# A change to a kernel

A Trainium2 kernel in Tile. Each change is traced through the code before it is run; then its result is given, and at the end why.

## The inputs

From the reference program:

~~~python
kernel_name = 'mk_seq_preln_d1_jaxref_r4_85541d'
_drawn_inputs = setup_inputs
def setup_inputs(seed: int=0):
    np.random.seed(seed)
    _w = jnp.asarray
    def _L0_attn_setup():
        import jax, jax.numpy as jnp
        import numpy as np
        B, T, D, H = (64, 128, 256, 256)
        key = jax.random.key(seed)
        k1, k2, k3 = jax.random.split(key, 3)
        scale = 0.02
        return {'x': jax.random.normal(k1, (B, T, D), dtype=jnp.float32), 'Wi': jax.random.normal(k2, (H, D), dtype=jnp.float32) * scale, 'bi': jnp.zeros((H,), dtype=jnp.float32), 'Wh': jax.random.normal(k3, (H, H), dtype=jnp.float32) * scale, 'bh': jnp.zeros((H,), dtype=jnp.float32)}
    _L0_attn_in = _L0_attn_setup()
    def _L0_ffn_setup():
        import jax, jax.numpy as jnp
        import numpy as np
        B, T, D = (4, 512, 256)
        H, DH, E, SEL = (8, 64, 5, 2)
        def _topk_mask(logits, k):
            _, idx = jax.lax.top_k(logits, k)
            return jnp.sum(jax.nn.one_hot(idx, logits.shape[-1], dtype=logits.dtype), axis=-2)
        key = jax.random.key(seed)
        ks = jax.random.split(key, 7)
        s = 0.02
        x = jax.random.normal(ks[0], (B, T, D), dtype=jnp.float32)
        Wq = jax.random.normal(ks[1], (D, H * DH), dtype=jnp.float32) * s
        Wk = jax.random.normal(ks[2], (D, H * DH), dtype=jnp.float32) * s
        Ws = jax.random.normal(ks[3], (D, H * E), dtype=jnp.float32) * s
        Wd = jax.random.normal(ks[4], (D, H * E), dtype=jnp.float32) * s
        Wv = jax.random.normal(ks[5], (E, D, DH), dtype=jnp.float32) * s
        Wo = jax.random.normal(ks[6], (E, DH, D), dtype=jnp.float32) * s
        return {'x': x, 'Wq': Wq, 'Wk': Wk, 'Ws': Ws, 'Wd': Wd, 'Wv': Wv, 'Wo': Wo}
    _L0_ffn_in = _L0_ffn_setup()
    _d = {'L0_attn_x': _L0_attn_in['x'], 'L0_attn_Wi': _L0_attn_in['Wi'], 'L0_attn_bi': _L0_attn_in['bi'], 'L0_attn_Wh': _L0_attn_in['Wh'], 'L0_attn_bh': _L0_attn_in['bh'], 'L0_ffn_Wq': _L0_ffn_in['Wq'], 'L0_ffn_Wk': _L0_ffn_in['Wk'], 'L0_ffn_Ws': _L0_ffn_in['Ws'], 'L0_ffn_Wd': _L0_ffn_in['Wd'], 'L0_ffn_Wv': _L0_ffn_in['Wv'], 'L0_ffn_Wo': _L0_ffn_in['Wo']}
    _x0 = _d['L0_attn_x']
    _d['L0_attn_x'] = jax.random.normal(jax.random.fold_in(jax.random.key(seed), 1), (2, 2048, 256), dtype=_x0.dtype)
    del _x0
    return _d
def setup_inputs(seed=0):
    import zlib
    import numpy as np
    out = dict(_drawn_inputs(seed))
    spreads = {'L0_attn_bi': (0.0, 0.1), 'L0_attn_bh': (0.0, 0.1)}
    factors = {'L0_ffn_Wq': 8.0,
     'L0_ffn_Wk': 8.0,
     'L0_ffn_Ws': 7.448,
     'L0_ffn_Wd': 5.795,
     'L0_ffn_Wv': 2.752,
     'L0_ffn_Wo': 2.773}
    for name, (base, spread) in spreads.items():
        noise = np.random.default_rng([zlib.crc32(name.encode()), seed]).standard_normal(out[name].shape)
        drawn = base * np.exp(spread * noise) if base else spread * noise
        out[name] = jnp.asarray(drawn.astype(out[name].dtype))
    for name, factor in factors.items():
        out[name] = (out[name] * factor).astype(out[name].dtype)
    return out
~~~

## The kernel

This version passes the check below.

~~~python
from contextlib import ExitStack
import concourse.bass as bass
import concourse.tile as tile
from concourse import mybir
from concourse.masks import make_identity
from concourse._compat import with_exitstack
F32 = mybir.dt.float32
I32 = mybir.dt.int32
AF = mybir.ActivationFunctionType
ALU = mybir.AluOpType
AX = mybir.AxisListType
P = 128
EPS = 1e-5
PSUM = bass.MemoryType.PSUM
@with_exitstack
def rnn_then_switchhead_kernel(
    ctx: ExitStack,
    tc: tile.TileContext,
    x: bass.AP,
    WiT: bass.AP,
    bi: bass.AP,
    WhT: bass.AP,
    bh: bass.AP,
    Wq: bass.AP,
    Wk: bass.AP,
    Ws: bass.AP,
    Wd: bass.AP,
    Wv: bass.AP,
    Wo: bass.AP,
    out: bass.AP,
):
    nc = tc.nc
    B, T, D = x.shape
    E, _, DH = Wv.shape
    H = Wq.shape[1] // DH
    KC = D // P
    NCH = T // P
    NP = H // 2
    QB = 512
    NQ = T // QB
    QS = QB // P
    ED = E * DH
    HE = H * E
    SCALE = float(DH) ** -0.5
    const = ctx.enter_context(tc.tile_pool(name="const", bufs=1))
    keep = ctx.enter_context(tc.tile_pool(name="keep", bufs=1))
    rw = ctx.enter_context(ExitStack())
    rconst = rw.enter_context(tc.tile_pool(name="rconst", bufs=1))
    xt = []
    for c in range(NCH):
        t = rconst.tile([P, B, D], F32, tag=f"x{c}", name=f"x{c}")
        xt.append(t)
    dram = ctx.enter_context(tc.tile_pool(name="dram", bufs=1, space=bass.MemoryType.DRAM))
    x1d = dram.tile([NCH, P, B, D], F32, name="x1d")
    xvd = dram.tile([B, NCH // 4, P, 4, DH, E], F32, name="xvd")
    def load_x(c):
        nc.sync.dma_start(
            out=xt[c], in_=x.rearrange("b (n s) d -> s n b d", s=NCH)[c]
        )
    load_x(0)
    wi = rconst.tile([P, KC, D], F32, name="wi")
    wh = rconst.tile([P, KC, D], F32, name="wh")
    bias = rconst.tile([P, 2, KC], F32, name="bias")
    bsum = rconst.tile([P, KC], F32, name="bsum")
    nc.scalar.dma_start(out=wi, in_=WiT.rearrange("(c p) h -> p c h", p=P))
    nc.scalar.dma_start(out=wh, in_=WhT.rearrange("(c p) h -> p c h", p=P))
    with nc.allow_non_contiguous_dma(reason="two columns of biases"):
        nc.scalar.dma_start(out=bias[:, 0, :], in_=bi.rearrange("(c p) -> p c", p=P))
        nc.scalar.dma_start(out=bias[:, 1, :], in_=bh.rearrange("(c p) -> p c", p=P))
    nc.vector.tensor_tensor(bsum, bias[:, 0, :], bias[:, 1, :], ALU.add)
    ident = const.tile([P, P], F32, name="ident")
    make_identity(nc, ident)
    for c in range(1, NCH):
        load_x(c)
    wsd = const.tile([P, KC, 2 * HE], F32, name="wsd")
    nc.scalar.dma_start(out=wsd[:, :, 0:HE], in_=Ws.rearrange("(c p) g -> p c g", p=P))
    nc.scalar.dma_start(out=wsd[:, :, HE:], in_=Wd.rearrange("(c p) g -> p c g", p=P))
    wq = const.tile([P, KC, H * DH], F32, name="wq")
    wk = const.tile([P, KC, H * DH], F32, name="wk")
    wv = const.tile([P, KC, E, DH], F32, name="wv")
    wo = const.tile([P, (ED + P - 1) // P, D], F32, name="wo")
    nc.sync.dma_start(out=wq, in_=Wq.rearrange("(c p) h -> p c h", p=P))
    nc.sync.dma_start(out=wk, in_=Wk.rearrange("(c p) h -> p c h", p=P))
    for kc in range(KC):
        nc.sync.dma_start(
            out=wv[:, kc], in_=Wv[:, kc * P : (kc + 1) * P, :].rearrange("e p k -> p e k")
        )
    wo_rows = Wo.rearrange("e k d -> (e k) d")
    o_chunks = [(i, min(P, ED - i)) for i in range(0, ED, P)]
    nc.vector.memset(wo[:, len(o_chunks) - 1, :], 0.0)
    for i, (r0, n) in enumerate(o_chunks):
        nc.sync.dma_start(out=wo[0:n, i, :], in_=wo_rows[r0 : r0 + n, :])
    ones32 = const.tile([P, 32], F32, name="ones32")
    nc.vector.memset(ones32, 1.0)
    ramp = const.tile([P, E], F32, name="ramp")
    for e in range(E):
        nc.vector.memset(ramp[:, e : e + 1], float(e))
    xn2T = keep.tile([P, KC, B, T], F32, name="xn2T")
    gates_all = keep.tile([P, NCH, B, 2 * HE], F32, name="gates_all")
    def stats(pool, mv, src, nm):
        st = pool.tile([P, 6], F32, tag="ln_st", name=f"st{nm}")
        nc.vector.bn_stats(st, src)
        nc.vector.bn_aggr(mv, st)
    def guess(pool, mv, n, nm):
        neg = pool.tile([P, n], F32, tag=f"ln_m{n}", name=f"m{nm}")
        nc.vector.tensor_scalar(neg, mv[:, :, 0], -1.0, None, ALU.mult)
        v = pool.tile([P, n], F32, tag=f"ln_v{n}", name=f"v{nm}")
        nc.vector.tensor_scalar(v, mv[:, :, 1], EPS, None, ALU.add)
        half = pool.tile([P, n], I32, tag=f"ln_i{n}", name=f"i{nm}")
        nc.vector.tensor_scalar(half, v.bitcast(I32), 1, None, ALU.logical_shift_right)
        y = pool.tile([P, n], I32, tag=f"ln_y{n}", name=f"y{nm}")
        nc.vector.tensor_scalar(y, half, -1.0, float(0x5F3759DF), ALU.mult, ALU.add)
        return neg, v, y.bitcast(F32)
    def newton(pool, v, y, n, steps, nm):
        for k in steps:
            a = pool.tile([P, n], F32, tag=f"ln_a{n}", name=f"a{nm}_{k}")
            nc.vector.scalar_tensor_tensor(a, y, -0.5, y, ALU.mult, ALU.mult)
            h = pool.tile([P, n], F32, tag=f"ln_h{n}", name=f"h{nm}_{k}")
            nc.vector.tensor_tensor(h, a, v, ALU.mult)
            z = pool.tile([P, n], F32, tag=f"ln_z{n}", name=f"z{nm}_{k}")
            nc.vector.scalar_tensor_tensor(z, h, 1.5, y, ALU.add, ALU.mult)
            y = z
        return y
    def scales(pool, mv, n, nm):
        neg, v, y = guess(pool, mv, n, nm)
        return neg, newton(pool, v, y, n, range(4), nm)
    def normalize(dst, src, neg, y, k, eng=nc.gpsimd):
        eng.tensor_scalar(
            dst, src, neg[:, k : k + 1], y[:, k : k + 1], ALU.add, ALU.mult
        )
    def choose(pool, b, c0, n, half, nm, logits):
        gl = gates_all[:, c0 : c0 + n, b, half * HE : (half + 1) * HE]
        g = gl.rearrange("p c (h e) -> p c h e", e=E)
        nc.scalar.copy(logits, gl)
        g0 = logits.rearrange("p c (h e) -> p c h e", e=E)
        rank = pool.tile([P, n, H, E], F32, tag="rank", bufs=1, name=f"rank{nm}")
        nc.scalar.copy(
            rank.rearrange("p c h e -> p (c h) e"),
            ramp.unsqueeze(1).to_broadcast([P, n * H, E]),
        )
        if not half:
            sg = pool.tile([P, n, HE], F32, tag="sg", bufs=1, name=f"sg{nm}")
            nc.scalar.activation(sg, gl, AF.Tanh, scale=0.5)
        later = []
        for d in range(1, E):
            a = pool.tile([P, n, H, E - d], F32, tag=f"later{d}", bufs=1, name=f"lt{nm}_{d}")
            nc.vector.tensor_tensor(a, g0[:, :, :, d:E], g[:, :, :, 0 : E - d], ALU.is_gt)
            later.append(a)
        def count(d):
            lo, hi = rank[:, :, :, 0 : E - d], rank[:, :, :, d:E]
            nc.gpsimd.tensor_tensor(lo, lo, later[d - 1], ALU.add)
            nc.gpsimd.tensor_tensor(hi, hi, later[d - 1], ALU.subtract)
        def take():
            rank_ = rank.rearrange("p c h e -> p c (h e)")
            if half:
                nc.gpsimd.tensor_scalar(gl, rank_, 1.5, None, ALU.is_lt)
                return
            nc.gpsimd.tensor_scalar(sg, sg, 0.5, 0.5, ALU.mult, ALU.add)
            nc.gpsimd.tensor_scalar(rank_, rank_, 1.5, None, ALU.is_lt)
            nc.gpsimd.tensor_tensor(gl, rank_, sg, ALU.mult)
        return [lambda d=d: count(d) for d in range(1, E)] + [take]
    S = NCH
    NS = P
    rst = rw.enter_context(tc.tile_pool(name="rst", bufs=1))
    xi = rst.tile([P, KC, S, B, NS], F32, name="xi")
    hs = rst.tile([P, KC, S, B, NS], F32, name="hs")
    ends = rst.tile([P, KC, B, NS + 1], F32, name="ends")
    ones = rst.tile([P, 1], F32, name="ones")
    nc.vector.memset(ends, 0.0)
    nc.vector.memset(ones, 1.0)
    with tc.tile_pool(name="prep", bufs=3) as pp, tc.tile_pool(
        name="lna", bufs=3
    ) as lnp, tc.tile_pool(name="ps_xi", bufs=4, space=PSUM) as ps_xi, tc.tile_pool(
        name="ps_t", bufs=3, space=PSUM
    ) as ps_t:
        c0 = 0
        for n in (1, 1, 2, 4, 4, 4):
            mv = pp.tile([P, n * B, 2], F32, tag=f"mv{n}", name=f"mva{c0}")
            for c in range(c0, c0 + n):
                for b in range(B):
                    stats(lnp, mv[:, (c - c0) * B + b, :], xt[c][:, b, :], f"a{c}_{b}")
            neg, y = scales(lnp, mv, n * B, f"a{c0}")
            for c in range(c0, c0 + n):
                xn = pp.tile([P, B, D], F32, tag="xn", name=f"xn{c}")
                for b in range(B):
                    normalize(xn[:, b, :], xt[c][:, b, :], neg, y, (c - c0) * B + b)
                tp = ps_t.tile([P, KC, B, P], F32, tag="tp", name=f"tpa{c}")
                for kc in range(KC):
                    for b in range(B):
                        nc.tensor.transpose(
                            tp[:, kc, b, :], xn[:, b, kc * P : (kc + 1) * P], ident
                        )
                xnT = pp.tile([P, KC, B, P], F32, tag="xnT", name=f"xnT{c}")
                nc.scalar.copy(xnT, tp)
                for mc in range(KC):
                    px = ps_xi.tile([P, B, P], F32, tag="px", name=f"px{c}_{mc}")
                    for kc in range(KC):
                        nc.tensor.matmul(
                            px.rearrange("p b n -> p (b n)"),
                            lhsT=wi[:, kc, mc * P : (mc + 1) * P],
                            rhs=xnT[:, kc].rearrange("p b n -> p (b n)"),
                            start=kc == 0,
                            stop=kc == KC - 1,
                        )
                    nc.scalar.activation(
                        xi[:, mc, c], px, AF.Identity, bias=bsum[:, mc : mc + 1]
                    )
            c0 += n
    TOL = 4 * 2.0**-23
    with tc.tile_pool(name="step", bufs=3) as sp, tc.tile_pool(
        name="ps_h", bufs=1, space=PSUM
    ) as ps_h, tc.tile_pool(name="ps_c", bufs=1, space=PSUM) as ps_c:
        def run(nm, from_zero, keep_states):
            prev = None if from_zero else (lambda kc, b: ends[:, kc, b, 0:NS])
            for s in range(S):
                dst = {}
                if keep_states:
                    h = hs[:, :, s]
                elif s == S - 1:
                    h = ends[:, :, :, 1:]
                else:
                    h = sp.tile([P, KC, B, NS], F32, tag="h", name=f"h{nm}_{s}")
                for b in range(B):
                    if prev is None:
                        for mc in range(KC):
                            nc.scalar.activation(h[:, mc, b, :], xi[:, mc, s, b, :], AF.Tanh)
                        continue
                    ph = [
                        ps_h.tile([P, NS], F32, tag=f"ph{b}_{mc}", name=f"ph{nm}_{s}_{b}_{mc}")
                        for mc in range(KC)
                    ]
                    pre = sp.tile([P, KC, NS], F32, tag=f"pre{b}", name=f"pre{nm}_{s}_{b}")
                    for mc in range(KC):
                        for kc in range(KC):
                            nc.tensor.matmul(
                                ph[mc],
                                lhsT=wh[:, kc, mc * P : (mc + 1) * P],
                                rhs=prev(kc, b),
                                start=kc == 0,
                                stop=kc == KC - 1,
                            )
                        nc.vector.tensor_tensor(
                            pre[:, mc, :], ph[mc], xi[:, mc, s, b, :], ALU.add
                        )
                        nc.scalar.activation(h[:, mc, b, :], pre[:, mc, :], AF.Tanh)
                prev = lambda kc, b, h=h: h[:, kc, b, :]
        run("a", True, False)
        run("b", False, True)
        N = KC * B * NS
        off = sp.tile([P, KC, B, NS], F32, tag="off", bufs=1, name="off")
        nc.vector.tensor_tensor(off, hs[:, :, S - 1], ends[:, :, :, 1:], ALU.subtract)
        good = sp.tile([P, KC, B, NS], F32, tag="good", bufs=1, name="good")
        nc.vector.tensor_scalar(good, off, TOL, None, ALU.is_le)
        nc.vector.scalar_tensor_tensor(good, off, -TOL, good, ALU.is_ge, ALU.mult)
        count = sp.tile([P, 1], F32, tag="count", bufs=1, name="count")
        nc.vector.tensor_reduce(count, good.rearrange("p c b n -> p (c b n)"), AX.X, ALU.add)
        pc = ps_c.tile([1, 1], F32, tag="pc", name="pc")
        nc.tensor.matmul(pc, lhsT=count, rhs=ones, start=True, stop=True)
        again = sp.tile([1, 1], I32, tag="again", bufs=1, name="again")
        nc.vector.tensor_scalar(again, pc, float(P * N) - 0.5, None, ALU.is_lt)
        flag = nc.values_load(again[0:1, 0:1], min_val=0, max_val=1)
        with tc.If(flag > 0):
            with tc.For_i(0, NS - 2, 1):
                nc.vector.tensor_copy(ends[:, :, :, 1:], hs[:, :, S - 1])
                run("c", False, True)
    with tc.tile_pool(name="rnn", bufs=2) as rp, tc.tile_pool(
        name="ln", bufs=2
    ) as lnp, tc.tile_pool(name="ps_tb", bufs=2, space=PSUM) as ps_t, tc.tile_pool(
        name="ps_tc", bufs=2, space=PSUM
    ) as ps_c, tc.tile_pool(name="ps_g", bufs=2, space=PSUM) as ps_g, tc.tile_pool(
        name="ps_x", bufs=2, space=PSUM
    ) as ps_x:
        GC = NCH // 2
        for g in range(2):
            mv = rp.tile([P, GC, 2], F32, tag="mv", name=f"mvb{g}")
            for k in range(GC):
                c = g * GC + k
                tp = ps_t.tile([P, B, KC, P], F32, tag="tp", name=f"tpb{c}")
                for b in range(B):
                    for kc in range(KC):
                        nc.tensor.transpose(tp[:, b, kc, :], hs[:, kc, c, b, :], ident)
                nc.vector.tensor_tensor(
                    xt[c], xt[c], tp.rearrange("p b c d -> p b (c d)"), ALU.add
                )
                nc.sync.dma_start(out=x1d[c], in_=xt[c])
                stats(lnp, mv[:, k, :], xt[c][:, 0, :], f"b{c}")
            neg, y = scales(lnp, mv, GC, f"b{g}")
            for k in range(0, GC, 2):
                c = g * GC + k
                xn = rp.tile([P, 2, D], F32, tag="xn2", name=f"xn2_{c}")
                tp = ps_c.tile([P, KC, 2, P], F32, tag="tc", name=f"tpc{c}")
                for o in range(2):
                    eng = nc.vector if o else nc.gpsimd
                    normalize(xn[:, o, :], xt[c + o][:, 0, :], neg, y, k + o, eng)
                    for kc in range(KC):
                        nc.tensor.transpose(
                            tp[:, kc, o, :], xn[:, o, kc * P : (kc + 1) * P], ident
                        )
                nc.scalar.copy(
                    xn2T[:, :, 0, c * P : (c + 2) * P], tp.rearrange("p k o n -> p k (o n)")
                )
                if k % 4 == 0:
                    pg = ps_g.tile([P, 4, 2 * HE], F32, tag="pg", name=f"pg{c}")
                for o in range(2):
                    for kc in range(KC):
                        nc.tensor.matmul(
                            pg[:, k % 4 + o, :],
                            lhsT=xn2T[:, kc, 0, (c + o) * P : (c + o + 1) * P],
                            rhs=wsd[:, kc, :],
                            start=kc == 0,
                            stop=kc == KC - 1,
                        )
                if k % 4 == 2:
                    nc.scalar.copy(gates_all[:, c - 2 : c + 2, 0, :], pg)
            for k in range(GC):
                c = g * GC + k
                px = ps_x.tile([P, E, DH], F32, tag="px", name=f"pxv{c}")
                for kc in range(KC):
                    nc.tensor.matmul(
                        px.rearrange("p e k -> p (e k)"),
                        lhsT=xn2T[:, kc, 0, c * P : (c + 1) * P],
                        rhs=wv[:, kc].rearrange("p e k -> p (e k)"),
                        start=kc == 0,
                        stop=kc == KC - 1,
                    )
                xw = rp.tile([P, DH, E], F32, tag="xw", name=f"xwv{c}")
                if k % 2:
                    nc.vector.tensor_copy(xw, px.rearrange("p e k -> p k e"))
                else:
                    nc.scalar.copy(xw, px.rearrange("p e k -> p k e"))
                nc.sync.dma_start(out=xvd[0, c // 4, :, c % 4], in_=xw)
    rw.close()
    U_T = NCH // 4
    LAG = U_T + 2
    RING = 2 * (LAG + 1) + 2
    big = ctx.enter_context(tc.tile_pool(name="big", bufs=1))
    ap = ctx.enter_context(tc.tile_pool(name="attn", bufs=2))
    ps_s = ctx.enter_context(tc.tile_pool(name="ps_s", bufs=2, space=PSUM))
    ps_o = ctx.enter_context(tc.tile_pool(name="ps_o", bufs=1, space=PSUM))
    ps_m = ctx.enter_context(tc.tile_pool(name="ps_m", bufs=2, space=PSUM))
    def misc(shape, nm):
        return ps_m.tile(shape, F32, tag="m", name=nm)
    heads = [(b, h) for b in range(B) for h in range(H)]
    units = [(i, n) for i in range(len(heads)) for n in range(NQ)]
    NT = len(units) * U_T
    k_of, v_of, q_of, xq_of, y_of = {}, {}, {}, {}, {}
    ring, m_of, mm_of, mx_of, top_of, o_of, den_of = {}, {}, {}, {}, {}, {}, {}
    HC = NCH // 2
    def keys(i, part):
        b, h = heads[i]
        if part == 0:
            k_of[i] = ap.tile([P, HC, P], F32, tag="k", name=f"k{i}")
        pk = misc([P, HC // 2, P], f"pk{i}_{part}")
        c0 = part * HC
        xc = xn2T[:, :, b, :].rearrange("p k (c o n) -> p k c o n", o=2, n=P)
        for kc in range(KC):
            for o in range(2):
                for g in range(0, DH, 32):
                    at_col = o * DH + g
                    nc.tensor.matmul(
                        pk[at_col : at_col + 32],
                        lhsT=wk[:, kc, h * DH + g : h * DH + g + 32],
                        rhs=xc[:, kc, c0 // 2 : (c0 + HC) // 2, o, :],
                        start=kc == 0,
                        stop=kc == KC - 1,
                        tile_position=(0, at_col),
                    )
        nc.scalar.copy(k_of[i][:, c0 // 2 : (c0 + HC) // 2, :], pk)
    def queries(i, part):
        b, h = heads[i]
        pq = misc([P, QB], f"pq{i}_{part}")
        for kc in range(KC):
            for o in range(2):
                n = 2 * part + o
                for g in range(0, DH, 32):
                    at_col = o * DH + g
                    nc.tensor.matmul(
                        pq[at_col : at_col + 32, :],
                        lhsT=wq[:, kc, h * DH + g : h * DH + g + 32],
                        rhs=xn2T[:, kc, b, n * QB : (n + 1) * QB],
                        start=kc == 0,
                        stop=kc == KC - 1,
                        tile_position=(0, at_col),
                    )
        q = ap.tile([P, QB], F32, tag="q", name=f"q{i}_{part}")
        qs = ap.tile([P, QB], F32, tag="qs", name=f"qs{i}_{part}")
        nc.scalar.mul(q, pq, SCALE)
        nc.sync.dma_start(out=qs[0:DH, :], in_=q[DH:P, :])
        nc.sync.dma_start(out=qs[DH:P, :], in_=q[0:DH, :])
        q_of[i, 2 * part] = (q, qs)
        q_of[i, 2 * part + 1] = (qs, q)
    def experts(b, c):
        pv = misc([P, E, DH], f"pv{b}_{c}")
        for kc in range(KC):
            nc.tensor.matmul(
                pv.rearrange("p e k -> p (e k)"),
                lhsT=xn2T[:, kc, b, c * P : (c + 1) * P],
                rhs=wv[:, kc].rearrange("p e k -> p (e k)"),
                start=kc == 0,
                stop=kc == KC - 1,
            )
        xw = ap.tile([P, DH, E], F32, tag="xw", name=f"xw{b}_{c}")
        nc.scalar.copy(xw, pv.rearrange("p e k -> p k e"))
        nc.sync.dma_start(out=xvd[b, c // 4, :, c % 4], in_=xw)
    def fetch(i, part):
        xq = ap.tile([P, 4, DH, E], F32, tag="xq", bufs=1, name=f"xq{i}_{part}")
        nc.sync.dma_start(out=xq, in_=xvd[heads[i][0], part])
        xq_of[i, part] = xq
    def mix(i, part):
        b, h = heads[i]
        if part == 0:
            v_of[i] = ap.tile([P, NCH, DH], F32, tag="v", name=f"v{i}")
        w = gates_all[:, 4 * part : 4 * part + 4, b, h * E : (h + 1) * E]
        wp = misc([P, 4, E], f"wp{i}_{part}")
        nc.vector.tensor_copy(wp, w)
        pr = ap.tile([P, 4, DH, E], F32, tag="pr", bufs=1, name=f"pr{i}_{part}")
        nc.vector.tensor_tensor(
            pr, xq_of.pop((i, part)), wp.unsqueeze(2).to_broadcast([P, 4, DH, E]), ALU.mult
        )
        xq_of["p", i, part] = pr
    def mix_sum(i, part):
        pr = xq_of.pop(("p", i, part))
        nc.vector.tensor_reduce(v_of[i][:, 4 * part : 4 * part + 4, :], pr, AX.X, ALU.add)
    def scores(t):
        i, n = units[t // HC]
        c = t % HC
        ss = ps_s.tile([P, 2, QB], F32, tag="s", name=f"s{t}")
        for o in range(2):
            half = slice(o * DH, (o + 1) * DH)
            nc.tensor.matmul(
                ss[:, o, :],
                lhsT=k_of[i][half, c, :],
                rhs=q_of[i, n][o][half, :],
                start=True,
                stop=True,
            )
        return ss
    def stage(t, ss):
        p = ap.tile([P, 2, QB], F32, tag="p", bufs=RING, name=f"p{t}")
        nc.scalar.copy(p, ss)
        ring[t] = p
    def largest(t, ss):
        u, c = t // HC, t % HC
        if c == 0:
            return
        if c == 1:
            m_of[u] = ap.tile([P, 2, QB], F32, tag="mx", bufs=1, name=f"m{u}")
        m = m_of[u]
        if c < HC - 1:
            nc.vector.tensor_tensor(m, ss, ring[t - 1] if c == 1 else m, ALU.max)
            return
        half = misc([P, QB], f"mh{u}")
        nc.vector.tensor_tensor(half, ss[:, 0, :], m[:, 0, :], ALU.max)
        nc.vector.tensor_tensor(m[:, 1, :], ss[:, 1, :], m[:, 1, :], ALU.max)
        mm_of[u] = ap.tile([P, QB], F32, tag="mm", bufs=1, name=f"mm{u}")
        nc.vector.tensor_tensor(mm_of[u], half, m[:, 1, :], ALU.max)
        m_of.pop(u)
    def turn_max(u):
        pm = misc([P, QS, P], f"pm{u}")
        mm = mm_of.pop(u)
        for s in range(QS):
            nc.tensor.transpose(pm[:, s, :], mm[:, s * P : (s + 1) * P], ident)
        mx_of[u] = (pm, ap.tile([P, QS], F32, tag="mq", name=f"mq{u}"))
    def reduce_max(u):
        pm, mq = mx_of[u]
        nc.vector.tensor_reduce(mq, pm, AX.X, ALU.max)
    def spread_max(u):
        _, mq = mx_of.pop(u)
        if u == len(units) - 1:
            pt = ps_s.tile([P, 2, QB], F32, tag="s", name=f"pt{u}")[:, 0, :]
            pt = pt.rearrange("p (s q) -> p s q", q=P)
        else:
            pt = misc([P, QS, P], f"pt{u}")
        for s in range(QS):
            nc.tensor.transpose(pt[:, s, :], mq[:, s : s + 1].to_broadcast([P, P]), ident)
        pt = pt.rearrange("p s q -> p (s q)")
        top_of[u] = (pt, ap.tile([P, QB], F32, tag="top", name=f"top{u}"))
        nc.scalar.copy(top_of[u][1], pt)
    def subtract(t):
        u, c = t // HC, t % HC
        p = ring[t]
        last = u == len(units) - 1 and c % 2 == 0
        eng, top = (nc.vector, top_of[u][0]) if c == 0 or last else (nc.gpsimd, top_of[u][1])
        eng.tensor_tensor(p, p, top.unsqueeze(1).to_broadcast([P, 2, QB]), ALU.subtract)
    def exponential(t):
        nc.scalar.activation(ring[t], ring[t], AF.Exp)
    def products(t):
        u, c = t // HC, t % HC
        i, _ = units[u]
        if c == 0:
            o_of[u] = ps_o.tile([P, QB], F32, tag="o", name=f"o{u}")
        for o in range(2):
            for g in range(0, DH, 32):
                at_col = o * DH + g
                nc.tensor.matmul(
                    o_of[u][at_col : at_col + 32, :],
                    lhsT=v_of[i][:, 2 * c + o, g : g + 32],
                    rhs=ring[t][:, o, :],
                    start=c == 0,
                    stop=c == HC - 1,
                    tile_position=(0, at_col),
                )
    def sums(t):
        u, c = t // HC, t % HC
        if c == 0:
            den_of[u] = ps_o.tile([P, QB], F32, tag="d", name=f"d{u}")
        for g in range(4):
            nc.tensor.matmul(
                den_of[u][32 * g : 32 * (g + 1), :],
                lhsT=ones32,
                rhs=ring[t + g // 2][:, g % 2, :],
                start=c == 0,
                stop=c == HC - 2,
                tile_position=(0, 32 * g),
            )
        ring.pop(t)
        ring.pop(t + 1)
    def take(u):
        o, d = o_of.pop(u), den_of.pop(u)
        os = ap.tile([P, QB], F32, tag="os", bufs=1, name=f"os{u}")
        nc.scalar.copy(os[0:DH, :], o[0:DH, :])
        nc.scalar.copy(os[DH:P, :], d[DH:P, :])
        nc.vector.tensor_tensor(os[0:DH, :], o[DH:P, :], os[0:DH, :], ALU.add)
        nc.vector.tensor_tensor(os[DH:P, :], d[0:DH, :], os[DH:P, :], ALU.add)
        o_of["s", u] = os
    def weigh(u):
        i, n = units[u]
        b, h = heads[i]
        os = o_of.pop(("s", u))
        po = misc([P, QS, P], f"po{u}")
        for s in range(QS):
            nc.tensor.transpose(po[:, s, :], os[:, s * P : (s + 1) * P], ident)
        den = ap.tile([P, QS], F32, tag="den", name=f"den{u}")
        nc.vector.tensor_reduce(
            den, po.rearrange("p s (g r) -> p s g r", r=32)[:, :, 2:4, 0], AX.X, ALU.add
        )
        rec = po[:, :, DH + 1 : DH + 2]
        nc.vector.reciprocal(rec, den.unsqueeze(2))
        mask = gates_all[:, n * QS : (n + 1) * QS, b, HE + h * E : HE + (h + 1) * E]
        mr = ap.tile([P, QS, E], F32, tag="mr", name=f"mr{u}")
        nc.vector.tensor_tensor(mr, rec.to_broadcast([P, QS, E]), mask, ALU.mult)
        return po, mr
    def masked(dst, po, mr, s, n):
        nc.vector.tensor_tensor(
            dst,
            po[:, s : s + n, 0:DH].unsqueeze(2).to_broadcast([P, n, E, DH]),
            mr[:, s : s + n].unsqueeze(3).to_broadcast([P, n, E, DH]),
            ALU.mult,
        )
    def close(u):
        i, n = units[u]
        b, h = heads[i]
        po, mr = weigh(u)
        if h == 0:
            y_of[b, n] = ap.tile([P, QS, E, DH], F32, tag="y", bufs=NQ, name=f"y{b}_{n}")
        y = y_of[b, n]
        pr = y if h == 0 else ap.tile([P, QS, E, DH], F32, tag="pro", bufs=1, name=f"pro{u}")
        masked(pr, po, mr, 0, QS)
        o_of["p", u] = (y, pr)
    def close_last(u):
        i, n = units[u]
        b, _ = heads[i]
        po, mr = weigh(u)
        y = y_of[b, n]
        pr = ap.tile([P, QS, E, DH], F32, tag="pro", bufs=1, name=f"pro{u}")
        for s in range(QS):
            masked(pr[:, s : s + 1], po, mr, s, 1)
            nc.vector.tensor_tensor(y[:, s], y[:, s], pr[:, s], ALU.add)
    def gather(u):
        y, pr = o_of.pop(("p", u))
        if y is not pr:
            nc.gpsimd.tensor_tensor(y, y, pr, ALU.add)
    yT_of = {}
    yT_all = [big.tile([P, len(o_chunks), P], F32, name=f"yT{k}") for k in range(2)]
    for yT in yT_all:
        nc.gpsimd.memset(yT[:, len(o_chunks) - 1, :], 0.0)
    def turn_out(b, c):
        yf = y_of[b, c // QS][:, c % QS].rearrange("p e k -> p (e k)")
        py = misc([P, len(o_chunks), P], f"py{b}_{c}")
        for k, (r0, m) in enumerate(o_chunks):
            nc.tensor.transpose(py[0:m, k, :], yf[:, r0 : r0 + m], ident)
        yT = yT_all[c % 2]
        full = sum(m == P for _, m in o_chunks)
        nc.scalar.copy(yT[:, 0:full, :], py[:, 0:full, :])
        for k, (r0, m) in enumerate(o_chunks):
            if m < P:
                nc.scalar.copy(yT[0:m, k, :], py[0:m, k, :])
        z = ap.tile([P, D], F32, tag="z", name=f"z{b}_{c}")
        nc.sync.dma_start(out=z, in_=x1d[c, :, b, :])
        yT_of[b, c] = (yT, z)
    def project_out(b, c):
        yT, z = yT_of.pop((b, c))
        pz = misc([P, D], f"pz{b}_{c}")
        for k, (r0, m) in enumerate(o_chunks):
            nc.tensor.matmul(
                pz,
                lhsT=yT[:, k, :],
                rhs=wo[:, k, :],
                start=k == 0,
                stop=k == len(o_chunks) - 1,
            )
        nc.vector.tensor_tensor(z, pz, z, ALU.add)
        nc.sync.dma_start(out=out[b].rearrange("(n s) d -> s n d", s=NCH)[c], in_=z)
    late = {}
    def load_late(b, c):
        late["x", c] = ap.tile([P, D], F32, tag="xl", name=f"xl{b}_{c}_{len(late)}")
        nc.sync.dma_start(out=late["x", c], in_=x1d[c, :, b, :])
    def stats_late(b, c):
        if c == 0:
            late["mv"] = ap.tile([P, NCH, 2], F32, tag="mvl", bufs=1, name=f"mvl{b}")
        stats(ap, late["mv"][:, c, :], late["x", c], f"l{b}_{c}")
    def scales_late(b, part):
        if part == 0:
            late["n"], late["v"], y = guess(ap, late["mv"], NCH, f"l{b}")
        else:
            y = late["s"][1]
        steps = ((0,), (1, 2), (3,))[part]
        late["s"] = late["n"], newton(ap, late["v"], y, NCH, steps, f"l{b}")
    def normalize_late(b, c):
        normalize(late["x", c], late["x", c], *late["s"], c)
    def turn_late(b, c):
        tp = misc([P, KC, P], f"tpl{b}_{c}")
        for kc in range(KC):
            nc.tensor.transpose(tp[:, kc, :], late["x", c][:, kc * P : (kc + 1) * P], ident)
        nc.scalar.copy(xn2T[:, :, b, c * P : (c + 1) * P], tp)
    def logits_late(b, c):
        pg = misc([P, 2 * HE], f"pgl{b}_{c}")
        for kc in range(KC):
            nc.tensor.matmul(
                pg,
                lhsT=xn2T[:, kc, b, c * P : (c + 1) * P],
                rhs=wsd[:, kc, :],
                start=kc == 0,
                stop=kc == KC - 1,
            )
        nc.scalar.copy(gates_all[:, c, b, :], pg)
    def gates(b, part, half, at_once):
        logits = misc([P, HC, HE], f"lg{b}_{part}_{half}")
        todo = choose(ap, b, part * HC, HC, half, f"{b}_{part}_{half}", logits)
        for f in todo if at_once else ():
            f()
        late["c"] = [] if at_once else todo
    def gates_go_on():
        late["c"].pop(0)()
    before, behind = {}, {}
    def at(table, T, f, *a):
        table.setdefault(T, []).append(lambda: f(*a))
    H_T = NQ * U_T
    for part in range(2):
        for half in range(2):
            at(behind, 2 * half + part, gates, 0, part, half, True)
    for i, (b, h) in enumerate(heads):
        T0 = i * H_T
        if i == 0:
            at(before, 0, keys, 0, 1)
        else:
            at(before, T0 - 2 * U_T + 1, keys, i, 0)
            at(before, T0 - 2 * U_T + 3, queries, i, 0)
            at(before, T0 - U_T + 1, keys, i, 1)
        at(before, T0 + 1, queries, i, 1)
        for part in range(4):
            if i == 0:
                T = LAG - 3 + part
                at(behind, T, mix, i, part)
                at(behind, T, mix_sum, i, part)
                at(behind, T - 1 if part else 0, fetch, i, part)
            else:
                T = T0 + U_T * (part - 3)
                if T < LAG + 4:
                    T = LAG + 2 * (part + 1)
                at(behind, T - 1, fetch, i, part)
                at(behind, T, mix, i, part)
                at(before, T + 1, mix_sum, i, part)
        if h == H - 3 and b + 1 < B:
            for c in range(NCH):
                at(behind, T0 + c, experts, b + 1, c)
    for b in range(1, B):
        T0 = (b - 1) * H * H_T + 2 * LAG + 3
        for c in range(NCH):
            T = T0 + c // 2 * U_T
            at(behind, T - 2 + c % 2, load_late, b, c)
            at(behind, T, stats_late, b, c)
        T0 += NCH // 2 * U_T
        for part in range(3):
            at(behind, T0, scales_late, b, part)
            T0 += U_T
        for c in range(NCH):
            T = T0 + 2 * c
            at(behind, T - 2, load_late, b, c)
            at(behind, T, normalize_late, b, c)
            at(behind, T + 2, turn_late, b, c)
            at(before, T + 4, logits_late, b, c)
        T0 += 2 * NCH + U_T
        for part in range(2):
            for half in range(2):
                at(behind, T0, gates, b, part, half, False)
                for k in range(E):
                    at(behind, T0 + 1 + k, gates_go_on)
                T0 += 2 * U_T
        assert T0 <= b * H * H_T
    for u, (i, n) in enumerate(units):
        b, h = heads[i]
        T1 = (u + 1) * U_T
        at(before, T1, turn_max, u)
        at(before, T1, reduce_max, u)
        at(behind, T1, spread_max, u)
        if u == len(units) - 1:
            at(behind, T1 + LAG, close_last, u)
            for s in range(QS):
                at(behind, T1 + LAG + 1 + s, turn_out, b, n * QS + s)
            for s in range(QS):
                at(behind, T1 + LAG + 2 + s, project_out, b, n * QS + s)
            continue
        at(behind, T1 + LAG, close, u)
        at(behind, T1 + LAG + 1, gather, u)
        if h == H - 1:
            for s in range(QS):
                at(behind, T1 + LAG + 2 + s, turn_out, b, n * QS + s)
                at(behind, T1 + LAG + 3 + s, project_out, b, n * QS + s)
    with tc.manual_schedule():
        queries(0, 0)
        keys(0, 0)
        for T in range(NT + LAG + U_T + 5):
            new = [t for t in (2 * T, 2 * T + 1) if T < NT]
            sub = [t for t in (2 * (T - LAG + 1), 2 * (T - LAG + 1) + 1) if 0 <= t < 2 * NT]
            old = [t for t in (2 * (T - LAG), 2 * (T - LAG) + 1) if 0 <= t < 2 * NT]
            u_old = (T - LAG) // U_T - 1
            done = (T - LAG) % U_T == 0 and 0 <= u_old < len(units)
            if done:
                take(u_old)
            if sub and sub[0] % HC == 0:
                subtract(sub[0])
            if old:
                exponential(old[1])
            for t in new:
                ss = scores(t)
                stage(t, ss)
                largest(t, ss)
            for t in sub:
                if t % HC:
                    subtract(t)
            for f in before.pop(T, []):
                f()
            for t in old:
                products(t)
            if old:
                sums(old[0])
            if sub:
                exponential(sub[0])
            for f in behind.pop(T, []):
                f()
        assert not before and not behind
def kernel(
    L0_attn_x,
    L0_attn_Wi,
    L0_attn_bi,
    L0_attn_Wh,
    L0_attn_bh,
    L0_ffn_Wq,
    L0_ffn_Wk,
    L0_ffn_Ws,
    L0_ffn_Wd,
    L0_ffn_Wv,
    L0_ffn_Wo,
):
    import numpy as np
    import concourse.bacc as bacc
    from concourse.bass_utils import run_bass_kernel_spmd
    ins = {
        "x": L0_attn_x,
        "WiT": np.asarray(L0_attn_Wi).T,
        "bi": L0_attn_bi,
        "WhT": np.asarray(L0_attn_Wh).T,
        "bh": L0_attn_bh,
        "Wq": L0_ffn_Wq,
        "Wk": L0_ffn_Wk,
        "Ws": L0_ffn_Ws,
        "Wd": L0_ffn_Wd,
        "Wv": L0_ffn_Wv,
        "Wo": L0_ffn_Wo,
    }
    nc = bacc.Bacc("TRN2", target_bir_lowering=False, num_devices=1)
    arrays, args = {}, []
    for name, a in ins.items():
        a = np.ascontiguousarray(a)
        arrays[f"in_{name}"] = a
        args.append(
            nc.dram_tensor(f"in_{name}", a.shape, mybir.dt.from_np(a.dtype), kind="ExternalInput").ap()
        )
    o = nc.dram_tensor("out_0", tuple(L0_attn_x.shape), F32, kind="ExternalOutput").ap()
    with tile.TileContext(nc) as tc:
        rnn_then_switchhead_kernel(tc, *args, o)
    r = run_bass_kernel_spmd(nc, [arrays], core_ids=[0])
    return r.results[0]["out_0"]
~~~

## The check

Each version is built for the chip and then run in the instruction-level simulator with its race detector on. The run must end, and the outputs must be finite and agree with the reference within bounds. A version can fail by a data race, a semaphore race, a deadlock, NaN or inf, wrong values, a read of memory that it has not written, or a refusal by the build. The simulator fills memory that was never written with NaN and refuses most reads of bytes that still belong to an earlier tile. Tile gives a tile its slot at its first write; tiles of one tag take their slots in the order in which the code first writes them, while other ready work may be reordered; a deadlock over slots is found when the kernel is built. The race detector takes semaphore waits and drains, with what follows from them, as order. Queue order serves between TensorE's matmuls and transposes, except in the row-tile case below; on another engine it does not order a compute instruction's write after an earlier compute instruction's read, whatever the distance. It also counts as data races, when nothing orders them, two engines on one PSUM bank and 32-partition quadrant, reads included; two matmuls from different row tiles of one tiling mode into one bank and quadrant; and two Pool instructions in which different Q7 cores both read or both write the same 16 partitions, the cores being counted from each operand's start partition. A wait on an engine's compute instruction covers its earlier compute instructions. Most reads of SBUF or PSUM bytes last written under another tensor's name are refused, padding included.

## Change 1, to the kernel above

~~~diff
--- before.py
+++ after.py
@@ -52,6 +52,7 @@
         xt.append(t)
     dram = ctx.enter_context(tc.tile_pool(name="dram", bufs=1, space=bass.MemoryType.DRAM))
     x1d = dram.tile([NCH, P, B, D], F32, name="x1d")
+    yd = dram.tile([B, T // 512, P, 4, E, DH], F32, name="yd")
     xvd = dram.tile([B, NCH // 4, P, 4, DH, E], F32, name="xvd")
     def load_x(c):
         nc.sync.dma_start(
@@ -332,7 +333,7 @@
     rw.close()
     U_T = NCH // 4
     LAG = U_T + 2
-    RING = 2 * (LAG + 1) + 2
+    RING = (LAG + 4, LAG + 3)
     big = ctx.enter_context(tc.tile_pool(name="big", bufs=1))
     ap = ctx.enter_context(tc.tile_pool(name="attn", bufs=2))
     ps_s = ctx.enter_context(tc.tile_pool(name="ps_s", bufs=2, space=PSUM))
@@ -399,7 +400,7 @@
                 start=kc == 0,
                 stop=kc == KC - 1,
             )
-        xw = ap.tile([P, DH, E], F32, tag="xw", name=f"xw{b}_{c}")
+        xw = ap.tile([P, DH, E], F32, tag="xw", bufs=1, name=f"xw{b}_{c}")
         nc.scalar.copy(xw, pv.rearrange("p e k -> p k e"))
         nc.sync.dma_start(out=xvd[b, c // 4, :, c % 4], in_=xw)
     def fetch(i, part):
@@ -413,14 +414,13 @@
         w = gates_all[:, 4 * part : 4 * part + 4, b, h * E : (h + 1) * E]
         wp = misc([P, 4, E], f"wp{i}_{part}")
         nc.vector.tensor_copy(wp, w)
-        pr = ap.tile([P, 4, DH, E], F32, tag="pr", bufs=1, name=f"pr{i}_{part}")
+        xq = xq_of[i, part]
         nc.vector.tensor_tensor(
-            pr, xq_of.pop((i, part)), wp.unsqueeze(2).to_broadcast([P, 4, DH, E]), ALU.mult
+            xq, xq, wp.unsqueeze(2).to_broadcast([P, 4, DH, E]), ALU.mult
         )
-        xq_of["p", i, part] = pr
     def mix_sum(i, part):
-        pr = xq_of.pop(("p", i, part))
-        nc.vector.tensor_reduce(v_of[i][:, 4 * part : 4 * part + 4, :], pr, AX.X, ALU.add)
+        xq = xq_of.pop((i, part))
+        nc.vector.tensor_reduce(v_of[i][:, 4 * part : 4 * part + 4, :], xq, AX.X, ALU.add)
     def scores(t):
         i, n = units[t // HC]
         c = t % HC
@@ -436,7 +436,7 @@
             )
         return ss
     def stage(t, ss):
-        p = ap.tile([P, 2, QB], F32, tag="p", bufs=RING, name=f"p{t}")
+        p = ap.tile([P, 2, QB], F32, tag=f"p{t % 2}", bufs=RING[t % 2], name=f"p{t}")
         nc.scalar.copy(p, ss)
         ring[t] = p
     def largest(t, ss):
@@ -480,7 +480,7 @@
         u, c = t // HC, t % HC
         p = ring[t]
         last = u == len(units) - 1 and c % 2 == 0
-        eng, top = (nc.vector, top_of[u][0]) if c == 0 or last else (nc.gpsimd, top_of[u][1])
+        eng, top = (nc.vector, top_of[u][0]) if c < 2 or last else (nc.gpsimd, top_of[u][1])
         eng.tensor_tensor(p, p, top.unsqueeze(1).to_broadcast([P, 2, QB]), ALU.subtract)
     def exponential(t):
         nc.scalar.activation(ring[t], ring[t], AF.Exp)
@@ -500,29 +500,33 @@
                     stop=c == HC - 1,
                     tile_position=(0, at_col),
                 )
-    def sums(t):
-        u, c = t // HC, t % HC
-        if c == 0:
+    def fold(t):
+        nc.gpsimd.dma_start(out=ring[t], in_=ring.pop(t + 1), accum_op=ALU.add)
+    def sums(t, t1, first, last):
+        u = t // HC
+        if first:
             den_of[u] = ps_o.tile([P, QB], F32, tag="d", name=f"d{u}")
         for g in range(4):
             nc.tensor.matmul(
                 den_of[u][32 * g : 32 * (g + 1), :],
                 lhsT=ones32,
-                rhs=ring[t + g // 2][:, g % 2, :],
-                start=c == 0,
-                stop=c == HC - 2,
+                rhs=ring[(t, t1)[g // 2]][:, g % 2, :],
+                start=first,
+                stop=last,
                 tile_position=(0, 32 * g),
             )
         ring.pop(t)
-        ring.pop(t + 1)
+        ring.pop(t1)
     def take(u):
-        o, d = o_of.pop(u), den_of.pop(u)
+        o = o_of.pop(u)
         os = ap.tile([P, QB], F32, tag="os", bufs=1, name=f"os{u}")
         nc.scalar.copy(os[0:DH, :], o[0:DH, :])
+        nc.vector.tensor_tensor(os[0:DH, :], o[DH:P, :], os[0:DH, :], ALU.add)
+        o_of["s", u] = os
+    def take_sums(u):
+        d, os = den_of.pop(u), o_of["s", u]
         nc.scalar.copy(os[DH:P, :], d[DH:P, :])
-        nc.vector.tensor_tensor(os[0:DH, :], o[DH:P, :], os[0:DH, :], ALU.add)
         nc.vector.tensor_tensor(os[DH:P, :], d[0:DH, :], os[DH:P, :], ALU.add)
-        o_of["s", u] = os
     def weigh(u):
         i, n = units[u]
         b, h = heads[i]
@@ -551,12 +555,14 @@
         i, n = units[u]
         b, h = heads[i]
         po, mr = weigh(u)
-        if h == 0:
-            y_of[b, n] = ap.tile([P, QS, E, DH], F32, tag="y", bufs=NQ, name=f"y{b}_{n}")
-        y = y_of[b, n]
-        pr = y if h == 0 else ap.tile([P, QS, E, DH], F32, tag="pro", bufs=1, name=f"pro{u}")
+        pr = ap.tile([P, QS, E, DH], F32, tag="pro", bufs=1, name=f"pro{u}")
         masked(pr, po, mr, 0, QS)
-        o_of["p", u] = (y, pr)
+        o_of["p", u] = pr
+    def fetch_y(u):
+        i, n = units[u]
+        b, _ = heads[i]
+        y_of[b, n] = ap.tile([P, QS, E, DH], F32, tag="y", name=f"y{b}_{n}")
+        nc.sync.dma_start(out=y_of[b, n], in_=yd[b, n])
     def close_last(u):
         i, n = units[u]
         b, _ = heads[i]
@@ -567,10 +573,17 @@
             masked(pr[:, s : s + 1], po, mr, s, 1)
             nc.vector.tensor_tensor(y[:, s], y[:, s], pr[:, s], ALU.add)
     def gather(u):
-        y, pr = o_of.pop(("p", u))
-        if y is not pr:
+        i, n = units[u]
+        b, h = heads[i]
+        pr = o_of.pop(("p", u))
+        if h == 0:
+            nc.sync.dma_start(out=yd[b, n], in_=pr)
+        elif h < H - 1:
+            nc.gpsimd.dma_start(out=yd[b, n], in_=pr, accum_op=ALU.add)
+        else:
+            y = y_of[b, n]
             nc.gpsimd.tensor_tensor(y, y, pr, ALU.add)
-    yT_of = {}
+    yT_of = {"n": 0}
     yT_all = [big.tile([P, len(o_chunks), P], F32, name=f"yT{k}") for k in range(2)]
     for yT in yT_all:
         nc.gpsimd.memset(yT[:, len(o_chunks) - 1, :], 0.0)
@@ -579,7 +592,8 @@
         py = misc([P, len(o_chunks), P], f"py{b}_{c}")
         for k, (r0, m) in enumerate(o_chunks):
             nc.tensor.transpose(py[0:m, k, :], yf[:, r0 : r0 + m], ident)
-        yT = yT_all[c % 2]
+        yT = yT_all[yT_of["n"] % 2]
+        yT_of["n"] += 1
         full = sum(m == P for _, m in o_chunks)
         nc.scalar.copy(yT[:, 0:full, :], py[:, 0:full, :])
         for k, (r0, m) in enumerate(o_chunks):
@@ -654,10 +668,10 @@
         if i == 0:
             at(before, 0, keys, 0, 1)
         else:
-            at(before, T0 - 2 * U_T + 1, keys, i, 0)
+            at(before, T0 - 2 * U_T + 2, keys, i, 0)
             at(before, T0 - 2 * U_T + 3, queries, i, 0)
-            at(before, T0 - U_T + 1, keys, i, 1)
-        at(before, T0 + 1, queries, i, 1)
+            at(before, T0 - U_T + 2, keys, i, 1)
+        at(before, T0 + 2, queries, i, 1)
         for part in range(4):
             if i == 0:
                 T = LAG - 3 + part
@@ -665,9 +679,7 @@
                 at(behind, T, mix_sum, i, part)
                 at(behind, T - 1 if part else 0, fetch, i, part)
             else:
-                T = T0 + U_T * (part - 3)
-                if T < LAG + 4:
-                    T = LAG + 2 * (part + 1)
+                T = max(T0 + U_T * (part - 3) + 2, LAG + 2)
                 at(behind, T - 1, fetch, i, part)
                 at(behind, T, mix, i, part)
                 at(before, T + 1, mix_sum, i, part)
@@ -689,7 +701,7 @@
             at(behind, T - 2, load_late, b, c)
             at(behind, T, normalize_late, b, c)
             at(behind, T + 2, turn_late, b, c)
-            at(before, T + 4, logits_late, b, c)
+            at(behind, T + 3, logits_late, b, c)
         T0 += 2 * NCH + U_T
         for part in range(2):
             for half in range(2):
@@ -704,23 +716,29 @@
         at(before, T1, turn_max, u)
         at(before, T1, reduce_max, u)
         at(behind, T1, spread_max, u)
+        outs = [(b, n * QS + s) for s in range(QS)]
         if u == len(units) - 1:
-            at(behind, T1 + LAG, close_last, u)
-            for s in range(QS):
-                at(behind, T1 + LAG + 1 + s, turn_out, b, n * QS + s)
-            for s in range(QS):
-                at(behind, T1 + LAG + 2 + s, project_out, b, n * QS + s)
+            outs = [(b, c) for c in range(n * QS - QS, n * QS + QS)]
+            todo = [(turn_out, *outs[0])]
+            for k, o in enumerate(outs):
+                todo += [(turn_out, *x) for x in outs[k + 1 : k + 2]] + [(project_out, *o)]
+            at(behind, T1, fetch_y, u)
+            for x in todo[:3] + [(take_sums, u), (close_last, u)] + todo[3:]:
+                at(behind, T1 + LAG, *x)
             continue
-        at(behind, T1 + LAG, close, u)
-        at(behind, T1 + LAG + 1, gather, u)
+        at(behind, T1 + LAG + 1, take_sums, u)
+        at(behind, T1 + LAG + 2, close, u)
+        at(behind, T1 + LAG + 3, gather, u)
         if h == H - 1:
-            for s in range(QS):
-                at(behind, T1 + LAG + 2 + s, turn_out, b, n * QS + s)
-                at(behind, T1 + LAG + 3 + s, project_out, b, n * QS + s)
+            at(behind, T1 + LAG, fetch_y, u)
+            if u < len(units) - 2:
+                for s in range(QS):
+                    at(behind, T1 + LAG + 4 + s, turn_out, *outs[s])
+                    at(behind, T1 + LAG + 5 + s, project_out, *outs[s])
     with tc.manual_schedule():
         queries(0, 0)
         keys(0, 0)
-        for T in range(NT + LAG + U_T + 5):
+        for T in range(NT + LAG + 1):
             new = [t for t in (2 * T, 2 * T + 1) if T < NT]
             sub = [t for t in (2 * (T - LAG + 1), 2 * (T - LAG + 1) + 1) if 0 <= t < 2 * NT]
             old = [t for t in (2 * (T - LAG), 2 * (T - LAG) + 1) if 0 <= t < 2 * NT]
@@ -736,15 +754,25 @@
                 ss = scores(t)
                 stage(t, ss)
                 largest(t, ss)
-            for t in sub:
-                if t % HC:
-                    subtract(t)
+            if sub and sub[0] % HC:
+                subtract(sub[0])
+            k = T - LAG
+            if 0 < k < NT - U_T + 1:
+                fold(2 * (k - 1))
+            if sub:
+                subtract(sub[1])
             for f in before.pop(T, []):
                 f()
             for t in old:
                 products(t)
-            if old:
-                sums(old[0])
+            if 3 <= k and k % 2 and k - 3 < NT - U_T:
+                t = 2 * (k - 3)
+                sums(t, t + 2, t % HC == 0, t % HC != 0)
+            if NT - 2 <= k < NT:
+                t0 = 2 * (NT - U_T)
+                for t in range(t0, t0 + 4, 2) if k == NT - 2 else ():
+                    sums(t, t + 1, t == t0, False)
+                sums(2 * k, 2 * k + 1, False, k == NT - 1)
             if sub:
                 exponential(sub[0])
             for f in behind.pop(T, []):
~~~

### Trace

1. The diff in order.
   - DRAM tile `yd` is added.
   - `RING` becomes (10, 9) for tags `p0` and `p1`.
   - `xw` drops to one slot.
   - `mix` works in place in `xq`, and tag `pr` goes.
   - `subtract` uses VectorE and PSUM `top` for c < 2.
   - `fold` is an accumulating Pool DMA from `ring[t+1]` into `ring[t]`.
   - `sums` takes two tiles, and `take` is split, with `take_sums` added.
   - `close` and `gather` accumulate heads in `yd`; `fetch_y` loads it into tag `y`, now 2 slots (it had `bufs=NQ`).
   - `yT` alternates by a counter.
   - Several `at` times move, and the tail is rewritten.
   - The loop now ends at `NT + LAG + 1`.

2. Constants: U_T=4, LAG=6, HC=8, NQ=4, 64 units, NT=256, t from 0 to 511, k=T-6. Space per partition: `p` grows from 16 to 19 slots of 4096 B, +12288. `pr` gives back 5120, `xw` 1280 and `y` 2×5120. The total falls by 4352 B, so no new pressure arises.

3. Does a `p` slot turn over too early? Even tile t=2j is staged at T=j. Its last reader is `sums` at k=j+3 (j even) or k=j+2 (j odd), so T≤j+9. The tenth successor is staged at j+10, so 10 slots suffice. Odd tile 2j+1 is last read by `fold` at k=j+1, T=j+7, and its slot is wanted at j+9. In the last unit the odd tiles are last read by `sums` instead, but nothing is staged from T=256 on. Both rings hold.

4. Is `fold` placed after `products` and before `sums`? `fold(2*(k-1))` runs at k from 1 to 252, so t runs from 0 to 502, exactly units 0 to 62. `products` read that pair at k-1. `sums(0,2)` comes at k=3, after the folds at k=1 and 2. The last one, `sums(500,502,False,True)`, comes at k=253. Unit 63 then sums its unfolded pairs at k=254 and 255. All data are float32, and the Trainium skill's DMA page assigns an accumulating DMA to GpSimd, where this one is issued. The accumulate warns of lost writes beside another access of the same bytes; the accesses are on tracked tiles, so Tile's semaphores order them.

5. Does tag `d` (one slot) cycle? Unit u closes its sums at T=4u+11. `take_sums(u)` is in `behind` at T1+7 = 4u+11, after that. The next unit opens at k=4u+7, T=4u+13. For u=62, `take_sums` is at T=259 and unit 63 opens at T=260. The sum of the four groups is still the whole denominator.

6. Is `pt` in PSUM still held when c=1 reads it? `spread_max` is at T1. Both subtractions come at T1+1, ahead of `before`, and `pt` keeps its slot until they have read it. `xq` in place: each next `fetch` lies behind the previous `mix_sum`; for i=1 the mixes fall at 8, 10, 14 and 18. The `yd` accumulates of successive heads are 16 trips apart, and `yd` gets its plain write at h=0 first. These close.

7. Tag `y`: how many tiles are live at once? `y_of[b, n] = ap.tile([P, QS, E, DH], F32, tag="y", ...)` has the pool's 2 slots. Ordinary unit: `fetch_y` at T1+6, last `turn_out` at T1+6+7=T1+13; the unit two later fetches at T1+14. That is fine while units go in order.

8. The tail does not.
   - u=60: T1=244, fetch 250, `turn_out` 254 to 257.
   - u=61: T1=248, fetch 254, `turn_out` 258 to 261.
   - u=62: T1=252, fetch 258, gather 261, `turn_out` 262.
   - u=63: `at(behind, T1, fetch_y, u)`, T=256, used at 262.

   First writes run 60, 61, 63, 62. Tile 63 takes tile 60's slot, free after T=257. Tile 62, written at 258, then has only tile 61's slot, which tile 61 keeps until `turn_out` s=3 at 261. Three tiles want two slots over 258 to 261.

9. Is that only a late load, or a cycle? The load of tile 62 is `nc.sync.dma_start(out=y_of[b, n], in_=yd[b, n])` on the SP queue at 258. After it on SP come the `z` loads of `turn_out(61)` for s=1, 2 and 3 (259 to 261). `project_out` s=1 at 260 does `nc.vector.tensor_tensor(z, pz, z, ALU.add)`, so `pz1` stays in `ps_m` until z1 has arrived, and z1 is behind the blocked load. The `misc` order is py1 (259), pz1, py2, po62 (260), pz2, py3 (261), over two slots. po62 or pz2 cannot be placed until pz1 is released. On TensorE, `turn_out` s=3 (py3), the reader that would release tile 61, stands behind both. Chain: load of y62 → release of y61 → py3 → po62/pz2 → pz1 → VectorE add → z1 load → queued behind the load of y62. That closes on itself.

10. Could reordering break it? Only if the z1 load overtakes `fetch_y(62)` on SP. This region is inside `with tc.manual_schedule()`, whose body is not printed; its name and the hand-timed tables point to code order on each queue, though that is not shown. z1 itself has a free slot, so a free scheduler could escape.

11. Remaining tail: `todo[:3]` reads y62 at 262 after `gather` at 261. `yT` alternates turn0, turn1, project0, turn2, so no live `yT` is overwritten. `pro` for `close_last` follows gather 62. T=262 is the last trip, and `behind` is emptied there.

12. Weighing: no wrong value, illegal operand or unordered access appears. The one fault is the `y` slots at T=258, with three live tiles in two slots and a closed wait chain when queues keep code order. The forecast is a deadlock over slots found at the build, with a remaining chance that the scheduler moves the `z` load ahead. In that case the riskiest access is `fold`, closed by the tracked dependence on `ring[t]`.

Verdict before the run: it deadlocks (chance of passing: 23 in 100).

### Result

The version deadlocked.

~~~text
DeadlockException: Deadlock detected!
Tile y1_2_13648 (needed by I-13649, InstDMACopy from kernel.py::565) is waiting for a slot of tag 'y' of pool 'attn' (bufs=2); all of that tag's slots are held by y1_1_13478, y1_3_13582.
Tile pz1_6_13746 (needed by I-13747, InstMatmult from kernel.py::609) is waiting for a slot of tag 'm' of pool 'ps_m' (bufs=2); all of that tag's slots are held by po62_13721, pz1_5_13707.
If the tiles on a line above must be live at the same time, raise bufs= for their tag or give some of them another tag.
  line 819, in kernel: with tile.TileContext(nc) as tc:
~~~

## Trying a fix

Steps 8 and 9 found this. `y1_2` is tile 62, refused while `y1_1` (61) and the early `y1_3` (63) hold both `y` slots; `pz1_6` is step 9's pz2, refused by `po62` and `pz1_5`. Unit 63's `fetch_y` must follow unit 61's last `turn_out`.

~~~diff
--- before.py
+++ after.py
@@ -723,5 +723,5 @@
             for k, o in enumerate(outs):
                 todo += [(turn_out, *x) for x in outs[k + 1 : k + 2]] + [(project_out, *o)]
-            at(behind, T1, fetch_y, u)
+            at(behind, T1 + LAG - 1, fetch_y, u)
             for x in todo[:3] + [(take_sums, u), (close_last, u)] + todo[3:]:
                 at(behind, T1 + LAG, *x)
~~~

The loads now run 60, 61, 62, 63. At T=261 unit 61's last `turn_out` is entered in `behind` before this load, so tile 63 takes the slot of tile 61, while tile 62 takes that of tile 60, free after 257. The load precedes `close_last` at 262, and no space is added. The remaining risk is a fault hidden behind the deadlock: the crowded `misc` slots of the last trip, or a race around `fold` or the `yd` accumulates. Chance of passing: 84 in 100.

The patched version passed the check.

The pass confirms that the deadlock is gone and that no second fault hid behind it; the patched version was not run on a chip. The patch cures the fault for the check. It gives up five trips of lead for one load. "must follow" is too strict for the place in the code: with two slots and unit 62's load left at 258, the transfer has to follow that `turn_out`, but the load may stand earlier on the queue if nothing that the release needs stands behind it. No run tested this option.

## Why change 1 failed

The check's text gives the rule: tiles of one tag get their slots in the code order of their first writes. A tile that finds all of that tag's slots held, as in the message, waits for a released slot. Whatever the number of slots, the release that a write waits for cannot stand behind work that this write blocks. Before the change `bufs=NQ` gave every tile of the tail its own slot, and `y` needed no load from `yd` on the sync queue.

On a chip. The build stops while the instructions are being ordered, so no program exists and nothing reaches a chip.

The trace in hindsight. The trace's forecast was right. Step 8 decided it, with the write order and the count of live tiles; step 9 followed the wait round through `z` and `ps_m`.

One statement in step 9 is false: "po62 or pz2 cannot be placed until pz1 is released". The message lists `po62` as a holder beside `pz1_5`; only `pz1_6` waits. `po62` could take the slot of `py1_6`, which ScalarE copies free, and it is then held by VectorE work behind the blocked add.

Step 10 left open whether the unprinted body of `manual_schedule` would let the `z` load overtake. The result settles that the build did not escape.

To carry over. When a change lowers the slots of a tag or moves the first write or last read of one of its tiles, list the first writes of that tag in code order with the last read of each tile. Then check whether the release that a blocked first write waits for needs anything behind it on its queue.
